# A change to a kernel

A Trainium2 kernel in raw Bass for eight cores. Each change is traced through the code before it is run; then its result is given, and at the end why.

## The inputs

From the reference program:

~~~python
kernel_name = 'mk_conv_preact_d2_conv_nchw384_r4_d43596'
_drawn_inputs = setup_inputs
def setup_inputs(seed: int=0):
    np.random.seed(seed)
    _w = jnp.asarray
    def _rec_inputs():
        import jax
        import jax.numpy as jnp
        _gk = jax.random.key(seed)
        x = -0.0001538 + 1 * jax.random.normal(jax.random.fold_in(_gk, 1), (16, 96, 32, 32), jnp.float32)
        return x
    x = _rec_inputs()
    def _L0_conv_setup():
        import jax, jax.numpy as jnp
        import numpy as np
        B, C, H, W = (16, 96, 32, 32)
        NUM_HEADS = 8
        HEAD_DIM = C // NUM_HEADS
        SCALE = HEAD_DIM ** (-0.5)
        key = jax.random.key(seed)
        k0, k1, k2, k3 = jax.random.split(key, 4)
        s = 0.02
        return {'x': jax.random.normal(k0, (B, C, H, W), dtype=jnp.float32), 'w_qkv': jax.random.normal(k1, (3 * C, C), dtype=jnp.float32) * s, 'w_proj': jax.random.normal(k2, (C, C), dtype=jnp.float32) * s, 'b_proj': jax.random.normal(k3, (C,), dtype=jnp.float32) * s}
    _L0_conv_all = _L0_conv_setup()
    _L0_conv_in = {k: v for k, v in _L0_conv_all.items() if k in ('w_qkv', 'w_proj', 'b_proj')}
    del _L0_conv_all
    def _L1_conv_setup():
        import jax, jax.numpy as jnp
        import numpy as np
        B, C, H, W = (32, 96, 28, 28)
        E, HID, K = (4, 96, 2)
        key = jax.random.key(seed)
        ks = jax.random.split(key, 5)
        x = jax.random.normal(ks[0], (B, C, H, W), jnp.float32)
        gate_w = jax.random.normal(ks[1], (C, E), jnp.float32) * 0.02
        gate_b = jnp.zeros((E,), jnp.float32)
        w1 = jax.random.normal(ks[2], (E, HID, C), jnp.float32) * 0.02
        b1 = jnp.zeros((E, HID), jnp.float32)
        w2 = jax.random.normal(ks[3], (E, C, HID), jnp.float32) * 0.02
        b2 = jnp.zeros((E, C), jnp.float32)
        return {'x': x, 'gate_w': gate_w, 'gate_b': gate_b, 'w1': w1, 'b1': b1, 'w2': w2, 'b2': b2}
    _L1_conv_all = _L1_conv_setup()
    _L1_conv_in = {k: v for k, v in _L1_conv_all.items() if k in ('gate_w', 'gate_b', 'w1', 'b1', 'w2', 'b2')}
    del _L1_conv_all
    return {'x': x, 'L0_conv_w_qkv': _L0_conv_in['w_qkv'], 'L0_conv_w_proj': _L0_conv_in['w_proj'], 'L0_conv_b_proj': _L0_conv_in['b_proj'], 'L1_conv_gate_w': _L1_conv_in['gate_w'], 'L1_conv_gate_b': _L1_conv_in['gate_b'], 'L1_conv_w1': _L1_conv_in['w1'], 'L1_conv_b1': _L1_conv_in['b1'], 'L1_conv_w2': _L1_conv_in['w2'], 'L1_conv_b2': _L1_conv_in['b2']}
def setup_inputs(seed=0):
    import zlib
    import numpy as np
    out = dict(_drawn_inputs(seed))
    spreads = {'L1_conv_gate_b': (0.0, 0.8), 'L1_conv_b1': (0.0, 0.324), 'L1_conv_b2': (0.0, 0.1)}
    factors = {'L0_conv_w_qkv': 8.0,
     'L0_conv_w_proj': 8.0,
     'L0_conv_b_proj': 3.049,
     'L1_conv_gate_w': 8.0}
    for name, (base, spread) in spreads.items():
        noise = np.random.default_rng([zlib.crc32(name.encode()), seed]).standard_normal(out[name].shape)
        drawn = base * np.exp(spread * noise) if base else spread * noise
        out[name] = jnp.asarray(drawn.astype(out[name].dtype))
    for name, factor in factors.items():
        out[name] = (out[name] * factor).astype(out[name].dtype)
    return out
~~~

## The kernel

This version passes the check below. Parts that the changes do not touch are left out, as marked.

~~~python
import struct
from contextlib import ExitStack
import concourse.bass as bass
from concourse import mybir
ALU = mybir.AluOpType
ACT = mybir.ActivationFunctionType
AX = mybir.AxisListType
F32 = mybir.dt.float32
BF16 = mybir.dt.bfloat16
I32 = mybir.dt.int32
CORES = 8
B, C, H, W = 16, 96, 32, 32
OWN = B // CORES
OTHERS = B - OWN
PASSES = OTHERS // OWN
N = H * W
NH, D = 8, 12
HG = 4
UNITS = NH // HG
GROUP = D * HG
SCALE = float(D) ** -0.5
P = 128
HALF = 512
HALVES = N // HALF
KT = N // P
QT = HALF // P
PARTS = 3
# ... lines 28 to 30 left out
VW = 32
LW = VW // UNITS
DW = NH * HALF // P
E, HID, K = 4, 96, 2
BLK = E * HID // P
# ... lines 36 to 40 left out
DURING_SEARCH = OWN
ROUNDS = 2 * OWN
STEPS = KT * UNITS * HALVES
ALL = OWN * STEPS
UNIT = KT
NUNITS = ALL // UNIT
HSTEPS = UNITS * KT
LEAD = 11
SLOTS = ALL + LEAD
SHARED = HG * QT
MAXIMA = tuple((u, 0, QT, UNIT * u) for u in range(NUNITS))
# ... lines 52 to 60 stand in the diff
def steps_end(m):
    _, _, tiles, first = MAXIMA[m]
    return first + tiles * UNIT // QT
def attended(slot):
    return slot - LEAD if slot >= LEAD else None
def searched(t):
    return SHARED + HG * (t - UNIT)
LATE = HG * (ALL - LEAD)
LATE_RING = (SC, SC + 1, SC + 2, MXB, MXB + 1, MXB + 2)
# ... lines 70 to 72 left out
    before = [n for n in range(i) if SCORE_BANKS[n] == SCORE_BANKS[i]]
# ... lines 74 to 87 left out
Y_BANKS = (MXB, MXB + 1, MXB + 2, ACC, MXB)
# ... lines 89 to 91 left out
def redo(b, what, half=None):
    return REDO * b + what if half is None else REDO * b + REDO_HALF + 6 * half + what
def misc_jobs(mixing):
    at = {}
    def put(slot, *job):
        at.setdefault(slot, []).append(job)
    for r in range(OWN):
        put(FIRST_MEANS + 2 * r, "mean", r)
# ... lines 100 to 106 stand in the diff
    put(NORM, "mean", OWN)
    put(GATE, "gate", 0)
    if mixing:
        for i, slot in enumerate(HIDDEN_SLOTS):
            put(slot, "hidden", i)
        put(TURN, "turn", 0)
    put(SLOTS, "den")
    put(SLOTS + 0.5, "inverse den")
    put(SLOTS + 1, "proj", OWN * HALVES - 1)
# ... lines 116 to 119 left out
        for half in range(HALVES):
# ... lines 121 to 124 left out
def wait(eng, sem, value):
    if value > 0:
        eng.wait_ge(sem, value)
def search_place(t, i):
    _, tile, tiles, first = MAXIMA[share(t)]
    h, r = divmod(HG * (t - first) + i, tiles * HALVES)
    return h, tile + r // HALVES, r % HALVES
def attention_mixture_kernel(nc, x, x_rest, wqk, wv, wp, gw, gb, w1, b1, w2, b2, b2_tiles, ident, gavg, spread_den,
                             one_row, expert_rows, out):
    with ExitStack() as ctx:
# ... lines 135 to 139 left out
        def sem(name):
            pass_sems.append(fixed(name))
            return pass_sems[-1]
        ps = ctx.enter_context(nc.psum_tensor("ps", [P, 8, HALF], F32))
        X = sb("X", [C, OWN, N])
        xn = sb("xn", [C, OWN, N])
        Qs = sb("Qs", [P, OWN, HALVES, UNITS, HG, HALF], BF16)
# ... lines 147 to 153 stand in the diff
        acc_sb = [sb(f"acc_sb{i}", [P, HALF]) for i in range(HALVES)]
        den = [sb(f"den{i}", [P, HALF]) for i in range(HALVES)]
        lc = [sb(f"lc{i}", [P, DW]) for i in range(HALVES)]
# ... lines 157 to 163 stand in the diff
        negm = [sb(f"negm{i}", [P, MR]) for i in range(2)]
        mts = sb("mts", [MR, P])
        mparts = sb("mparts", [MR, PARTS, P], BF16)
        identity = sb("identity", [P, P])
        gavg_sb = sb("gavg_sb", [C, C])
        wqk_sb = sb("wqk_sb", [C, 2, C])
# ... lines 170 to 180 left out
        ones = sb("ones", [P, P])
# ... lines 182 to 193 left out
        scale = sb("scale", [P, OWN, KT])
# ... lines 195 to 211 left out
        q_dram = nc.dram_tensor("q_scratch", (OWN, HALVES, PARTS, UNITS, D, HG * HALF), BF16).ap()
        k_dram = nc.dram_tensor("k_scratch", (OWN, PARTS, UNITS, D, HG * N), BF16).ap()
# ... lines 214 to 216 left out
        w_mean, w_qk, w_in = fixed("w_mean"), fixed("w_qk"), fixed("w_in")
# ... lines 218 to 223 left out
        queued, shifted = fixed("queued"), sem("shifted")
        saved, more_in, redone, stored_again = fixed("saved"), fixed("more_in"), fixed("redone"), fixed("stored_again")
        x_in = [[sem(f"x_in{b}{i}") for i in range(HALVES)] for b in range(OWN)]
        chain_v, chain_p = sem("chain_v"), sem("chain_p")
        gn_in, gn_lg, gn_sd, gn_out = sem("gn_in"), sem("gn_lg"), sem("gn_sd"), sem("gn_out")
# ... lines 229 to 238 stand in the diff
        misc_ready, misc_out = sem("misc_ready"), sem("misc_out")
        mx_ready, max_done, negm_ready = sem("mx_ready"), sem("max_done"), sem("negm_ready")
        mparts_ready = sem("mparts_ready")
        mrow_in = [sem(f"mrow_in{i}") for i in range(2)]
        st_ready, exp_done, pv_done, acc_out = sem("st_ready"), sem("exp_done"), sem("pv_done"), sem("acc_out")
        lc_in, rl_ready, r_out, l_in = sem("lc_in"), sem("rl_ready"), sem("r_out"), sem("l_in")
        den_ready, on_ready = sem("den_ready"), sem("on_ready")
        first_spread, first_spread_out = sem("first_spread"), sem("first_spread_out")
        h_xn, e_in, e_out = sem("h_xn"), sem("e_in"), sem("e_out")
        scale_ready, cnt_in = sem("scale_ready"), sem("cnt_in")
        hid_ready, hid_out = sem("hid_ready"), sem("hid_out")
# ... lines 250 to 262 stand in the diff
        block = ctx.enter_context(nc.Block())
# ... lines 264 to 279 stand in the diff
                sp.wait_ge(q_out[b][half], q_stored(b, half))
                for c in range(PARTS):
                    sp.dma_start(Qs[c * PARTS * D:(c + 1) * PARTS * D, b, half, g].rearrange("p h n -> p (h n)"),
                                 q_dram[b, half, :, g].rearrange("k d n -> d k n")).then_inc(q_in[b][half][g], 16)
            def place_max(m):
                u, tile, tiles, _ = MAXIMA[m]
                b, half, g = unit(u)
                for k in range(PARTS):
                    sp.wait_ge(mparts_ready, PARTS * m + k + 1)
                    sp.dma_start(Qs[PAIRS + k:PAIRS + k + 1, b, half, g, :, tile * P:(tile + tiles) * P],
                                 mparts[0:HG * tiles, k, :]).then_inc(mrow_in[m % 2], 16)
            def collect_den(hh):
                half = hh % HALVES
                sp.wait_ge(acc_out, hh + 1)
                sp.dma_start(lc[half][:], acc_sb[half][D:P:LW, :]).then_inc(lc_in, 16)
            def spread_den_rows(hh):
                half = hh % HALVES
                sp.wait_ge(rl_ready, hh + 1)
                sp.dma_start(r_dram[half].rearrange("h (c w) -> (h c) w", w=DW), lc[half][:]).then_inc(r_out, 16)
# ... lines 299 to 330 stand in the diff
                todo[3 * UNIT + 1] = [(load_image_parts, 1)]
                for slot in sorted(todo):
# ... lines 333 to 339 stand in the diff
                    load_q(0, half, g)
            def store_image(qk):
                sp.wait_ge(parts_ready, PARTS * (qk + 1))
                if qk == 0:
                    for half in range(HALVES):
                        store_q(1, half)
                else:
                    for k in range(PARTS):
                        store_k(1, k)
# ... lines 349 to 356 left out
            def load_image(b, src):
                for half in range(HALVES):
                    cols = slice(half * HALF, (half + 1) * HALF)
# ... lines 360 to 402 left out
        def _(pe):
            def run_pass(mixing):
                jobs, number = misc_jobs(mixing)
                def turn(*job):
                    wait(pe, misc_out, number[job])
                def mean(r):
# ... lines 409 to 411 left out
                    turn("mean", r)
                    pe.matmul(ps[0:C, MISC, 0:GRP * HALVES * 6], same[:],
                              placed[:, r].rearrange("c t k -> c (t k)"), start=True, stop=True).then_inc(misc_ready, 1)
                def keep_warm(n, bank):
                    for _ in range(n):
                        pe.matmul(ps[:, bank, :], warm[:, 0:P], warm[:, P:], start=True, stop=True)
                def project_pad(qk, half, i):
# ... lines 419 to 449 stand in the diff
                    turn("v", b, i)
                    n = KT // 2
                    for k in range(n):
                        kt = i * n + k
                        mm = pe.matmul(ps[:, MISC, k * C:(k + 1) * C], xn[:, b, kt * P:(kt + 1) * P], wv_sb[:],
                                       start=True, stop=True)
                    mm.then_inc(misc_ready, 1)
# ... lines 457 to 465 stand in the diff
                    rows = HG * MAXIMA[m][2]
                    pe.wait_ge(negm_ready, m + 1)
                    turn("max", m)
                    pe.transpose(ps[0:rows, MISC, 0:P], negm[m % 2][:, 0:rows], identity[:]).then_inc(misc_ready, 1)
                def proj(hh):
# ... lines 471 to 473 left out
                    pe.matmul(ps[0:C, MISC, :], wp_sb[:], on[hh % HALVES][:],
                              start=True, stop=True).then_inc(misc_ready, 1)
                def den_():
                    pe.wait_ge(acc_out, OWN * HALVES)
                    turn("den")
                    for q in range(QT):
                        mm = pe.matmul(ps[:, MISC, q * NH:(q + 1) * NH], acc_sb[1][:, q * P:(q + 1) * P],
                                       spread_sb[:, 0:P:LW], start=True, stop=True)
                    mm.then_inc(misc_ready, 1)
                def inverse_den():
                    pe.wait_ge(den_ready, 1)
                    turn("inverse den")
                    for q in range(QT):
                        mm = pe.matmul(ps[:, MISC, q * P:(q + 1) * P], den_rows[:, q * P:(q + 1) * P], identity[:],
                                       start=True, stop=True)
                    mm.then_inc(misc_ready, 1)
                def gate(b):
                    turn("gate", b)
                    for t in range(KT):
                        if t % QT == 0:
                            pe.wait_ge(h_xn, HALVES * b + t // QT + 1)
                        mm = pe.matmul(ps[:, MISC, t * E:(t + 1) * E], xn[:, b, t * P:(t + 1) * P], gw_sb[:],
# ... lines 496 to 541 left out
                def do_jobs(slot):
                    for job in jobs.get(slot, ()):
                        does[job[0]](*job[1:])
                def score_t(a, j):
                    m = share(a)
                    u, tile, tiles, first = MAXIMA[m]
# ... lines 548 to 558 left out
                    elif searched is not None:
                        pe.wait_ge(max_done, searched + 1)
                    for n in range(QT // tiles):
                        kt = (a - first) * (QT // tiles) + n
                        mm = pe.matmul(ps[:, bank, n * queries:(n + 1) * queries],
                                       Ks[0:ROWS, b, g, j, kt * P:(kt + 1) * P],
                                       Qs[0:ROWS, b, half, g, j, tile * P:tile * P + queries], start=True, stop=True)
                    mm.then_inc(st_ready, 1)
                def score_m(t, i):
                    u, tile, tiles, first = MAXIMA[share(t)]
                    b, half, g = unit(u)
                    h, qt, kh = search_place(t, i)
                    m = searched(t) + i
# ... lines 572 to 578 stand in the diff
                def prob_v(a, part):
                    u, tile, tiles, first = MAXIMA[share(a)]
                    b, half, g = unit(u)
                    queries = tiles * P
                    several = QT // tiles
                    todo = {1: (0,), 2: (1,), 3: (2, 3)}[part] if several == QT else (0,) if part == (2 if a < LATE // HG else 3) else ()
# ... lines 585 to 592 stand in the diff
                        pe.wait_ge(exp_done, HG * (a + 1))
                    for n in todo:
                        kt = (a - first) * several + n
                        for j in range(HG):
                            mm = pe.matmul(ps[VW * j:VW * (j + 1), ACC, tile * P:tile * P + queries],
                                           V[b][:, kt, HG * g + j, :], probs[:, a % 2, j, n * queries:(n + 1) * queries],
                                           start=a % HSTEPS == 0 and n == 0, stop=a % HSTEPS == HSTEPS - 1)
                        if n == several - 1:
                            mm.then_inc(pv_done, 1)
                for bank in PAD_BANKS:
                    keep_warm(2, bank)
                keep_warm(2, MXB)
                do_jobs(FIRST_MEANS)
                keep_warm(8, MXB)
                project_pad(0, 0, 0)
# ... lines 608 to 628 stand in the diff
                        pe.wait_ge(second_out, len(PIECES))
                    for j in range(HG):
                        if a is not None:
                            score_t(a, j)
                        if slot < ALL:
                            score_m(slot, j)
                        if a and j:
# ... lines 636 to 641 stand in the diff
                for j in range(1, HG):
                    prob_v(ALL - 1, j)
                done, spreads = 0, 0
                for slot, more, halves, idle in TAIL:
                    do_jobs(slot)
                    if mixing:
                        for n in range(done, done + more):
# ... lines 649 to 677 left out
            with pe.If(done == 0):
# ... lines 679 to 684 left out
                for b in range(OWN):
# ... lines 686 to 688 left out
                    for half in range(HALVES):
# ... lines 690 to 704 left out
                        for q in range(QT):
                            mm = pe.matmul(ps[0:C, MXB + 1, q * P:(q + 1) * P], b2_tiles_sb[:, half * QT + q], coef_t[:],
# ... lines 707 to 709 left out
        def _(act):
            def run_pass(mixing):
                jobs, number = misc_jobs(mixing)
                def left(*job):
                    act.wait_ge(misc_ready, number[job] + 1)
                def deviation(r):
                    it = slice(r, r + 1)
                    act.wait_ge(misc_out, number["mean", r] + 1)
                    nc.scalar.activation(lg[:, it], mv[:, r, 1:2], ACT.Ln, bias=eps[:]).then_inc(gn_lg, 1)
                    act.wait_ge(gn_lg, r + 1)
                    nc.scalar.activation(sc[:, it], lg[:, it], ACT.Exp, scale=-0.5).then_inc(gn_sd, 1)
                def v(b, i):
# ... lines 722 to 725 left out
                    src = ps[:, MISC, 0:n * C].rearrange("p (k h d) -> p k h d", k=n, d=D)
                    for g in range(UNITS):
                        heads = slice(HG * g, HG * (g + 1))
                        ins = nc.scalar.copy(V[b][:, i * n:(i + 1) * n, heads, LW * g:LW * g + D], src[:, :, heads, :])
                    ins.then_inc(misc_out, 1)
# ... lines 731 to 737 stand in the diff
                    rows = HG * MAXIMA[m][2]
                    left("max", m)
                    wait(act, mparts_ready, PARTS * m)
                    nc.scalar.copy(mts[0:rows], ps[0:rows, MISC, 0:P]).then_inc(misc_out, 1)
                def turn_(b):
                    left("turn", b)
                    nc.scalar.copy(scale_t[:, b], ps[0:KT, MISC, 0:P]).then_inc(misc_out, 1)
                def spread(b, half):
                    left("spread", b, half)
                    nc.scalar.copy(scale_c[:, b, half * HALF:(half + 1) * HALF], ps[0:C, MISC, :]).then_inc(misc_out, 1)
                does = {"v": v, "max": max_, "turn": turn_, "spread": spread}
                def do_jobs(slot):
                    for job in jobs.get(slot, ()):
                        if job[0] in does:
                            does[job[0]](*job[1:])
# ... lines 753 to 758 left out
                def copy_acc(hh):
                    act.wait_ge(pv_done, HSTEPS * (hh + 1))
# ... lines 761 to 803 stand in the diff
                        if a is not None and a < ALL:
                            if j == 0:
                                wait(act, pv_done, a - 1)
                            if a == 0 and j == 0:
                                act.wait_ge(max_done, SHARED)
                            act.wait_ge(st_ready, HG * a + j + 1)
                            nc.scalar.activation(probs[:, a % 2, j, :], ps[:, SCORE_BANKS[HG * a + j], :], ACT.Exp,
                                                 scale=SCALE).then_inc(exp_done, 1)
# ... lines 812 to 853 left out
            with act.If(done == 0):
# ... lines 855 to 859 left out
                for b in range(OWN):
                    act.wait_ge(redone, redo(b, REDO_COPY))
                    nc.scalar.copy(coef_t[:], ps[0:E * KT, MISC, 0:P]).then_inc(redone, 1)
                    for half in range(HALVES):
                        cols = slice(half * HALF, (half + 1) * HALF)
# ... lines 865 to 870 left out
        def _(dve):
            def over_e(v):
                return v.unsqueeze(2).broadcast_to([P, KT, E])
            def run_pass(mixing):
                jobs, number = misc_jobs(mixing)
# ... lines 876 to 880 left out
                def left(*job):
                    dve.wait_ge(misc_ready, number[job] + 1)
                def item_stats(r, half):
                    return nc.vector.bn_stats(stats[:, r, half, :], X[:, r % OWN, half * HALF:(half + 1) * HALF])
                def gather(r):
                    if r == 0:
                        dve.wait_ge(place_in, 16)
                    nc.vector.tensor_tensor(
                        placed[:, r], stats[:, r].rearrange("c h k -> c (h k)").unsqueeze(1).broadcast_to([C, GRP, HALVES * 6]),
                        place[:].unsqueeze(2).broadcast_to([C, GRP, HALVES * 6]), ALU.mult).then_inc(gn_in, 1)
                def mean(r):
                    it = slice(r, r + 1)
                    left("mean", r)
# ... lines 894 to 900 stand in the diff
                    dve.wait_ge(gn_sd, r + 1)
                    link(nc.vector.scalar_tensor_tensor(out=nt[:, it], in0=sc[:, it], scalar=var[:, it], in1=sc[:, it],
                                                        op0=ALU.mult, op1=ALU.mult))
                    link(nc.vector.tensor_scalar(nt[:, it], nt[:, it], -0.5, 1.5, ALU.mult, ALU.add))
                    link(nc.vector.tensor_tensor(sc[:, it], sc[:, it], nt[:, it], ALU.mult))
                    nc.vector.scalar_tensor_tensor(out=bi[:, it], in0=mv[:, r, 0:1], scalar=-1.0, in1=sc[:, it],
                                                   op0=ALU.mult, op1=ALU.mult).then_inc(gn_out, 1)
                    dve.wait_ge(gn_out, r + 1)
                def normalise(r, half):
# ... lines 910 to 927 stand in the diff
                    b, half = divmod(hh, HALVES)
                    cols = slice(half * HALF, (half + 1) * HALF)
                    left("proj", hh)
                    nc.vector.tensor_tensor(X[:, b, cols], ps[0:C, MISC, :], X[:, b, cols], ALU.add).then_inc(misc_out, 1)
                    dve.wait_ge(misc_out, number["proj", hh] + 1)
# ... lines 933 to 939 left out
                def den_():
                    left("den")
                    nc.vector.reciprocal(den_t[:], ps[:, MISC, 0:QT * NH]).then_inc(misc_out, 1)
                    dve.wait_ge(misc_out, number["den",] + 1)
# ... lines 944 to 1007 left out
                def count():
                    left("count")
                    nc.vector.tensor_scalar(raised[:], ps[:, MISC, 0:K * E], 0.5, None, ALU.is_gt).then_inc(misc_out, 1)
                    dve.wait_ge(misc_out, number["count",] + 1)
                does = {"mean": mean, "proj": proj, "den": den_,
                        "inverse den": inverse_den, "gate": gate, "hidden": hidden, "count": count}
                def do_jobs(slot):
                    for job in jobs.get(slot, ()):
                        if job[0] in does:
                            does[job[0]](*job[1:])
# ... lines 1018 to 1022 left out
                    gather(b)
                image_stats(0)
                do_jobs(FIRST_MEANS)
# ... lines 1026 to 1043 stand in the diff
                for slot in range(UNIT, SLOTS + 1):
                    if slot < ALL:
                        m = share(slot)
                        u, tile, tiles, _ = MAXIMA[m]
                        for i in range(HG):
                            n = searched(slot) + i
                            h, qt, kh = search_place(slot, i)
                            dve.wait_ge(mx_ready, n + 1)
                            nc.vector.tensor_reduce(hm[u % 2][:, h, qt, kh:kh + 1], ps[:, MXB + n % ROT, :],
                                                    AX.X, ALU.max).then_inc(max_done, 1)
                        if slot + 1 == steps_end(m):
                            dve.wait_ge(max_done, searched(slot + 1))
                            if m >= 2:
                                dve.wait_ge(misc_ready, number["max", m - 2] + 1)
# ... lines 1058 to 1113 left out
            with dve.If(done == 0):
# ... lines 1115 to 1127 left out
                for b in range(OWN):
# ... lines 1129 to 1137 left out
                    for half in range(HALVES):
                        cols = slice(half * HALF, (half + 1) * HALF)
# ... lines 1140 to 1146 left out
        def _(pool):
            def run_pass(mixing):
                jobs, number = misc_jobs(mixing)
# ... lines 1150 to 1154 left out
                def split(dst, src, done):
                    one = ones[0:src.shape[0], 0:1].broadcast_to(list(src.shape))
                    for i in range(PARTS - 1):
                        done[1] += 1
                        nc.gpsimd.tensor_tensor(dst[i], src, one, ALU.mult).then_inc(done[0], 1)
                        pool.wait_ge(done[0], done[1])
                        if i < PARTS - 2:
# ... lines 1162 to 1168 stand in the diff
                    if m:
                        pool.wait_ge(mrow_in[(m - 1) % 2], 16 * PARTS * ((m - 1) // 2 + 1))
                    split([mparts[0:rows, i, :] for i in range(PARTS)], mts[0:rows], max_parts)
                def split_qk(which):
                    pool.wait_ge(second_out, 2 if which == 1 else 4)
                    if which == 0:
# ... lines 1175 to 1182 stand in the diff
                    pool.wait_ge(l_in, 16 * (hh + 1))
                    if hh >= HALVES:
                        pool.wait_ge(misc_ready, number["proj", hh - HALVES] + 1)
                    nc.gpsimd.tensor_tensor(on[half][:], acc_sb[half][:], den[half][:], ALU.mult).then_inc(on_ready, 1)
                todo = {}
                for m in range(len(MAXIMA)):
# ... lines 1189 to 1205 stand in the diff
                    for do, which in todo[slot]:
                        do(which)
                if mixing:
                    for half in range(HALVES):
                        cols = slice(half * HALF, (half + 1) * HALF)
                        pool.wait_ge(y_out, half + 1)
                        nc.gpsimd.tensor_tensor(res[:, 0, cols], res[:, 0, cols], X[:, 0, cols], ALU.add).then_inc(res_ready[0], 1)
# ... lines 1213 to 1226 left out
            done = pool.value_load(complete[0:1, 0:1], min_val=0, max_val=1)
# ... lines 1228 to 1270 left out
    for core in range(CORES):
# ... lines 1272 to 1280 left out
~~~

## The check

Each version is built for the chip and then run in the instruction-level simulator with its race detector on. The run must end, and the outputs must be finite and agree with the reference within bounds. A version can fail by a data race, a semaphore race, a deadlock, NaN or inf, wrong values, a read of memory that it has not written, or a refusal by the build. The simulator fills memory that was never written with NaN and refuses most reads of bytes that still belong to an earlier tile.

## Change 1, to the kernel above

~~~diff
--- before.py
+++ after.py
@@ -52,9 +52,12 @@
 SC, MXB, ACC, MISC = 0, 3, 6, 7
 ROT = 3
 PAD_BANKS = (SC, SC + 1, SC + 2)
-PIECE_BANKS = (MXB + 2, ACC, ACC, ACC)
-SECOND_BANKS = (SC, SC + 1, SC + 2, ACC)
-SECOND = {UNIT: (0,), UNIT + 1: (1,), UNIT + 2: (2, 3)}
+RING = 4
+DIFFER_BANKS = (SC, SC + 1, SC + 2, MISC)
+HALF_BANKS = (MXB, MXB + 1, MXB + 2, ACC)
+LATER_BANK = SC
+SECOND_BANKS = (SC + 1, SC + 2, ACC, SC)
+SECOND = {UNIT: (0,), UNIT + 1: (1, 2), UNIT + 2: (3,)}
 FIRST_MEANS = -5
 def share(t):
     return max(m for m, (_, _, _, first) in enumerate(MAXIMA) if first <= t)
@@ -100,7 +103,7 @@
     for m in range(len(MAXIMA)):
         put(steps_end(m), "max", m)
     for i in range(2):
-        put(UNIT - 2 + i, "v", 0, i)
+        put(UNIT + i, "v", 0, i)
         put(UNIT + 1 + i, "v", 1, i)
     for hh in range(OWN * HALVES - 1):
         put(acc_slot(hh) + 8, "proj", hh)
@@ -147,7 +150,10 @@
         Ks = sb("Ks", [P, OWN, UNITS, HG, N], BF16)
         V = [sb(f"V{i}", [P, KT, NH, VW]) for i in range(OWN)]
         qkf = sb("qkf", [C, 2, N])
-        rest = qkf[:].rearrange("c w (i n) -> c (w i) n", n=HALF)
+        first = Qs[:, 1].rearrange("p i g h n -> p (i g h n)").bitcast(F32)
+        k_first, q0, kd = first[:, 0:N], first[:, N:N + HALF], first[:, N + HALF:2 * N]
+        k0, k1 = k_first[:, 0:HALF], k_first[:, HALF:N]
+        k_rest, q_rest = first[:, 2 * N:3 * N], first[:, 3 * N:3 * N + HALF]
         parts_all = sb("parts_all", [P, 2, PARTS, N], BF16)
         parts = parts_all[0:C]
         probs = sb("probs", [P, 2, HG, HALF])
@@ -157,7 +163,7 @@
         den_t = sb("den_t", [P, QT * NH])
         den_rows = sb("den_rows", [P, QT * P])
         on = [sb(f"on{i}", [P, HALF]) for i in range(HALVES)]
-        q0, k1, kd = on[0], den[0], den[1]
+        q_later = on[1][0:C]
         raise_by = probs[:].rearrange("p t h n -> p (t h) n")
         MR = HG * QT
         hm = [sb(f"hm{i}", [P, HG, QT, HALVES]) for i in range(2)]
@@ -229,10 +235,12 @@
         xn_first, xn_ready = [sem(f"xn_first{i}") for i in range(HALVES)], sem("xn_ready")
         pad_mm, q0_ready, k1_ready, kd_ready = sem("pad_mm"), sem("q0_ready"), sem("k1_ready"), sem("kd_ready")
         differ, raised_by = sem("differ"), sem("raised_by")
-        first_mm, first_hi, first_rest = sem("first_mm"), sem("first_hi"), sem("first_rest")
-        first_mid, first_mid_p, first_parts = sem("first_mid"), sem("first_mid_p"), sem("first_parts")
+        k0_ready, k_parts, q_parts = sem("k0_ready"), sem("k_parts"), sem("q_parts")
+        k_hi, k_sub, k_mid, q_hi, q_sub, q_mid = (
+            sem(n) for n in ("k_hi", "k_sub", "k_mid", "q_hi", "q_sub", "q_mid"))
+        later_mm, later_out, later_parts = sem("later_mm"), sem("later_out"), sem("later_parts")
         second_mm, second_out, parts_ready = sem("second_mm"), sem("second_out"), sem("parts_ready")
-        k_out = [[sem(f"k_out{b}{k}") for k in range(PARTS)] for b in range(OWN)]
+        k_out = [sem(f"k_out{b}") for b in range(OWN)]
         q_out = [[sem(f"q_out{b}{i}") for i in range(HALVES)] for b in range(OWN)]
         k_in = [[sem(f"k_in{b}{g}") for g in range(UNITS)] for b in range(OWN)]
         q_in = [[[sem(f"q_in{b}{i}{g}") for g in range(UNITS)] for i in range(HALVES)] for b in range(OWN)]
@@ -250,13 +258,14 @@
         y_ready, y_out = sem("y_ready"), sem("y_out")
         res_ready = [sem(f"res_ready{b}") for b in range(OWN)]
         PIECES = ((1, 0), (1, 1), (0, 0), (0, 1))
-        K_PIECES, Q_PIECES = (0, 1), (2, 3)
         WEIGHTS = ((wv_sb, wv), (identity, ident), (wp_sb, wp), (gw_sb, gw), (w1_sb, w1), (b1_sb, b1), (w2_sb, w2),
                    (b2_sb, b2), (spread_sb, spread_den), (one_row_sb, one_row))
         W_ALL = 16 * (len(WEIGHTS) + 1)
         WEIGHTS_MORE = ((expert_sb, expert_rows), (b2_tiles_sb, b2_tiles))
+        def k_stored(b):
+            return 16 * (HG if b == 0 else PARTS)
         def q_stored(b, half):
-            return 16 * PARTS if (b, half) == (0, 0) else 16
+            return 16 * HG if (b, half) == (0, 0) else 16
         def unit(u):
             b, i = divmod(u, HALVES * UNITS)
             return b, i // UNITS, i % UNITS
@@ -264,16 +273,18 @@
         @block.sync
         def _(sp):
             def store_k(b, k):
-                sp.dma_start(k_dram[b, k].rearrange("g d (h n) -> (g d h) n", n=N), parts[:, 1, k]).then_inc(
-                    k_out[b][k], 16)
-            def store_q_part(b, half, k):
-                sp.dma_start(q_dram[b, half, k].rearrange("g d (h n) -> (g d h) n", n=HALF),
-                             parts[:, 0, k, half * HALF:(half + 1) * HALF]).then_inc(q_out[b][half], 16)
+                sp.dma_start(k_dram[b, k].rearrange("g d (h n) -> (g d h) n", n=N), parts[:, 1, k]).then_inc(k_out[b], 16)
+            def store_k_first(j):
+                sp.dma_start(k_dram[0, :, :, :, j * N:(j + 1) * N].rearrange("k g d n -> (g d) k n"),
+                             parts_all[VW * j:VW * j + UNITS * D, 1]).then_inc(k_out[0], 16)
+            def store_q_first(j):
+                sp.dma_start(q_dram[0, 0, :, :, :, j * HALF:(j + 1) * HALF].rearrange("k g d n -> (g d) k n"),
+                             parts_all[VW * j:VW * j + UNITS * D, 0, :, 0:HALF]).then_inc(q_out[0][0], 16)
             def store_q(b, half):
                 sp.dma_start(q_dram[b, half].rearrange("k g d (h n) -> (g d h) k n", n=HALF),
                              parts[:, 0, :, half * HALF:(half + 1) * HALF]).then_inc(q_out[b][half], 16)
             def load_k(b, g, k):
-                sp.wait_ge(k_out[b][k], 16)
+                sp.wait_ge(k_out[b], k_stored(b))
                 sp.dma_start(Ks[k * PARTS * D:(k + 1) * PARTS * D, b, g].rearrange("p h n -> p (h n)"),
                              k_dram[b, k, g].unsqueeze(1).broadcast_to([D, PARTS, HG * N])).then_inc(k_in[b][g], 16)
             def load_q(b, half, g):
@@ -299,32 +310,28 @@
                 sp.wait_ge(r_out, 16 * (hh + 1))
                 sp.dma_start(den[half][:], r_dram[half].unsqueeze(1).broadcast_to([NH, LW, HALF])).then_inc(l_in, 16)
             def run_pass():
-                sp.wait_ge(first_hi, len(K_PIECES))
-                store_k(0, 0)
-                sp.wait_ge(first_mid, len(K_PIECES))
-                store_k(0, 1)
-                sp.wait_ge(first_hi, len(K_PIECES) + 1)
-                store_q_part(0, 0, 0)
-                sp.wait_ge(first_parts, len(K_PIECES))
-                store_k(0, 2)
-                sp.wait_ge(first_mid_p, 1)
-                store_q_part(0, 0, 1)
+                sp.wait_ge(k_hi, 1)
+                sp.wait_ge(k_mid, 1)
+                sp.wait_ge(k_parts, 1)
+                for j in range(HG):
+                    store_k_first(j)
+                sp.wait_ge(q_hi, 1)
+                sp.wait_ge(q_mid, 1)
+                sp.wait_ge(q_parts, 1)
+                for j in range(HG):
+                    store_q_first(j)
                 sp.wait_ge(key_ones, 1)
-                for k in range(PARTS):
-                    load_k(0, 1, k)
-                sp.wait_ge(first_parts, len(K_PIECES) + 1)
-                store_q_part(0, 0, 2)
-                load_q(0, 0, 1)
-                for k in range(PARTS):
-                    load_k(0, 0, k)
-                load_q(0, 0, 0)
+                for g in (1, 0):
+                    for k in range(PARTS):
+                        load_k(0, g, k)
+                    load_q(0, 0, g)
                 todo = {}
                 for m in range(len(MAXIMA)):
                     todo.setdefault(steps_end(m) + 0.5, []).append((place_max, m))
                 for hh in range(OWN * HALVES - 1):
                     todo.setdefault(acc_slot(hh) + 0.6, []).append((collect_den, hh))
                     todo.setdefault(acc_slot(hh) + 3.6, []).append((spread_den_rows, hh))
-                todo[UNIT] = [(store_half, 1), (load_half, 1)]
+                todo[UNIT + 1] = [(store_half, 1), (load_half, 1)]
                 todo[2 * UNIT + 1] = [(store_image, 0)]
                 todo[2 * UNIT + 2] = [(load_image_parts, 0)]
                 todo[3 * UNIT] = [(store_image, 1)]
@@ -333,7 +340,7 @@
                     for do, which in todo[slot]:
                         do(which)
             def store_half(half):
-                sp.wait_ge(first_parts, len(PIECES))
+                sp.wait_ge(later_parts, PARTS)
                 store_q(0, half)
             def load_half(half):
                 for g in range(UNITS):
@@ -419,31 +426,30 @@
                     pe.wait_ge(w_qk, 16)
                     pe.wait_ge(xn_first[half], 1)
                     for j in range(HG):
-                        mm = pe.matmul(ps[VW * j:VW * j + D, PAD_BANKS[i], :], wqk_sb[:, qk, j:GROUP:HG],
+                        mm = pe.matmul(ps[VW * j:VW * j + UNITS * D, PAD_BANKS[i], :], wqk_sb[:, qk, j:C:HG],
                                        xn[:, 0, half * HALF:(half + 1) * HALF], start=True, stop=True)
                     mm.then_inc(pad_mm, 1)
-                def project_first(i):
-                    which, half = PIECES[i]
-                    if i in Q_PIECES:
-                        pe.wait_ge(first_rest, i)
-                    pe.matmul(ps[0:C, PIECE_BANKS[i], :], wqk_sb[:, which, :], xn[:, 0, half * HALF:(half + 1) * HALF],
-                              start=True, stop=True).then_inc(first_mm, 1)
                 def difference(n):
                     qt, j = divmod(n, HG)
                     if n == 0:
                         pe.wait_ge(q0_ready, 1)
                         pe.wait_ge(k1_ready, 1)
+                        pe.wait_ge(k0_ready, 1)
                         pe.wait_ge(kd_ready, 1)
-                    wait(pe, raised_by, n - ROT + 1)
-                    pe.matmul(ps[:, SC + n % ROT, :], q0[VW * j:VW * j + D, qt * P:(qt + 1) * P],
+                    if DIFFER_BANKS[n % RING] == MISC and n < RING:
+                        pe.wait_ge(misc_out, number["mean", 1] + 1)
+                    wait(pe, raised_by, n - RING + 1)
+                    pe.matmul(ps[:, DIFFER_BANKS[n % RING], :], q0[VW * j:VW * j + D, qt * P:(qt + 1) * P],
                               kd[VW * j:VW * j + D, :], start=True, stop=True).then_inc(differ, 1)
                 def score_half(n):
                     qt, j = divmod(n, HG)
-                    if MXB + n % ROT == PIECE_BANKS[0] and n < ROT:
-                        pe.wait_ge(first_rest, 1)
-                    wait(pe, max_done, n - ROT + 1)
-                    pe.matmul(ps[:, MXB + n % ROT, :], q0[VW * j:VW * j + D, qt * P:(qt + 1) * P],
+                    wait(pe, max_done, n - RING + 1)
+                    pe.matmul(ps[:, HALF_BANKS[n % RING], :], q0[VW * j:VW * j + D, qt * P:(qt + 1) * P],
                               k1[VW * j:VW * j + D, :], start=True, stop=True).then_inc(mx_ready, 1)
+                def project_later():
+                    pe.wait_ge(raised_by, SHARED)
+                    pe.matmul(ps[0:C, LATER_BANK, :], wqk_sb[:, 0, :], xn[:, 0, HALF:N],
+                              start=True, stop=True).then_inc(later_mm, 1)
                 def v(b, i):
                     if b == 1:
                         pe.wait_ge(xn_ready, 1)
@@ -457,9 +463,10 @@
                 def project_second(i):
                     which, half = PIECES[i]
                     pe.wait_ge(xn_ready, 1)
-                    if i == 0:
-                        pe.wait_ge(raised_by, SHARED)
-                        pe.wait_ge(first_rest, len(PIECES))
+                    if SECOND_BANKS[i] == ACC:
+                        pe.wait_ge(max_done, SHARED)
+                    elif SECOND_BANKS[i] == LATER_BANK:
+                        pe.wait_ge(later_out, 1)
                     pe.matmul(ps[0:C, SECOND_BANKS[i], :], wqk_sb[:, which, :], xn[:, 1, half * HALF:(half + 1) * HALF],
                               start=True, stop=True).then_inc(second_mm, 1)
                 def max_(m):
@@ -572,7 +579,10 @@
                     if t % UNIT == 0 and i == 0:
                         pe.wait_ge(k_in[b][g], 16 * PARTS)
                         pe.wait_ge(q_in[b][half][g], 16 * PARTS)
-                    wait(pe, max_done, m - ROT + 1)
+                    if m < SHARED + ROT:
+                        pe.wait_ge(max_done, SHARED - RING + m % ROT + 1)
+                    else:
+                        pe.wait_ge(max_done, m - ROT + 1)
                     pe.matmul(ps[:, MXB + m % ROT, :], Qs[0:PAIRS, b, half, g, h, qt * P:(qt + 1) * P],
                               Ks[0:PAIRS, b, g, h, kh * HALF:(kh + 1) * HALF],
                               start=True, stop=True).then_inc(mx_ready, 1)
@@ -585,8 +595,6 @@
                     if part == 1:
                         if a % STEPS == 0:
                             pe.wait_ge(misc_out, number["v", b, 1] + 1)
-                        if a == 0:
-                            pe.wait_ge(first_rest, len(PIECES))
                         if a % HSTEPS == 0:
                             wait(pe, acc_out, a // HSTEPS)
                     if todo:
@@ -608,21 +616,13 @@
                 project_pad(1, 1, 1)
                 do_jobs(FIRST_MEANS + 2)
                 project_pad(1, 0, 2)
-                for i in K_PIECES:
-                    project_first(i)
                 for n in range(SHARED + 2):
-                    if n == 5:
-                        project_first(2)
-                    if n == 10:
-                        project_first(3)
-                    if n == 13:
-                        pe.wait_ge(w_in, W_ALL)
-                        do_jobs(UNIT - 2)
                     if n < SHARED:
                         difference(n)
                     if n >= 2:
                         score_half(n - 2)
-                do_jobs(UNIT - 1)
+                project_later()
+                pe.wait_ge(w_in, W_ALL)
                 for slot in range(UNIT, SLOTS):
                     a = attended(slot)
                     if a == 0:
@@ -636,6 +636,8 @@
                             prob_v(a - 1, j)
                         if j == 2:
                             do_jobs(slot)
+                        if a is None:
+                            keep_warm(2, SECOND_BANKS[SECOND[slot][-1]])
                     for i in SECOND.get(slot, ()):
                         project_second(i)
                 keep_warm(3, SCORE_BANKS[HG * (ALL - 1) - 1])
@@ -731,7 +733,6 @@
                 def second_qk(i):
                     which, half = PIECES[i]
                     act.wait_ge(second_mm, i + 1)
-                    act.wait_ge(first_parts, len(PIECES))
                     nc.scalar.copy(qkf[:, which, half * HALF:(half + 1) * HALF], ps[0:C, SECOND_BANKS[i], :]).then_inc(
                         second_out, 1)
                 def max_(m):
@@ -761,43 +762,38 @@
                     wait(act, on_ready, hh - 1)
                     nc.scalar.copy(acc_sb[hh % HALVES][:], ps[:, ACC, :]).then_inc(acc_out, 1)
                 deviation(0)
-                def first_mid_part(i):
-                    which, half = PIECES[i]
-                    act.wait_ge(first_rest, i + 1)
-                    nc.scalar.copy(parts[:, which, 1, half * HALF:(half + 1) * HALF], rest[:, i]).then_inc(first_mid, 1)
-                def first_hi_part(i):
-                    which, half = PIECES[i]
-                    act.wait_ge(first_mm, i + 1)
-                    nc.scalar.copy(parts[:, which, 0, half * HALF:(half + 1) * HALF],
-                                   ps[0:C, PIECE_BANKS[i], :]).then_inc(first_hi, 1)
                 def raise_(n):
                     act.wait_ge(differ, n + 1)
                     wait(act, max_done, n - 2 * HG + 1)
-                    nc.scalar.activation(raise_by[:, n % (2 * HG)], ps[:, SC + n % ROT, :], ACT.Relu).then_inc(raised_by, 1)
+                    nc.scalar.activation(raise_by[:, n % (2 * HG)], ps[:, DIFFER_BANKS[n % RING], :],
+                                         ACT.Relu).then_inc(raised_by, 1)
                 act.wait_ge(gn_out, 1)
                 nc.scalar.activation(xn[:, 0, HALF:N], X[:, 0, HALF:N], ACT.Identity, bias=bi[:, 0:1],
                                      scale=sc[:, 0:1]).then_inc(xn_first[1], 1)
                 act.wait_ge(pad_mm, 2)
-                nc.scalar.copy(k1[:], ps[:, PAD_BANKS[1], :]).then_inc(k1_ready, 1)
+                nc.scalar.copy(k1, ps[:, PAD_BANKS[1], :]).then_inc(k1_ready, 1)
                 deviation(1)
-                first_hi_part(0)
-                first_hi_part(1)
-                raise_(0)
-                first_mid_part(0)
-                raise_(1)
-                first_mid_part(1)
-                for n in range(2, SHARED):
+                act.wait_ge(kd_ready, 1)
+                nc.scalar.copy(k0, ps[:, PAD_BANKS[2], :]).then_inc(k0_ready, 1)
+                act.wait_ge(k0_ready, 1)
+                act.wait_ge(k1_ready, 1)
+                nc.scalar.copy(parts_all[:, 1, 0], k_first).then_inc(k_hi, 1)
+                for n in range(SHARED):
                     raise_(n)
-                    if n == 4:
-                        first_hi_part(2)
-                    if n == 8:
-                        first_hi_part(3)
-                    if n == SHARED - 2:
-                        do_jobs(UNIT - 2)
+                    if n == 0:
+                        act.wait_ge(q0_ready, 1)
+                        nc.scalar.copy(parts_all[:, 0, 0, 0:HALF], q0).then_inc(q_hi, 1)
+                    if n == 3:
+                        act.wait_ge(k_sub, 1)
+                        nc.scalar.copy(parts_all[:, 1, 1], k_rest).then_inc(k_mid, 1)
+                    if n == 5:
+                        act.wait_ge(q_sub, 1)
+                        nc.scalar.copy(parts_all[:, 0, 1, 0:HALF], q_rest).then_inc(q_mid, 1)
+                act.wait_ge(later_mm, 1)
+                nc.scalar.copy(q_later, ps[0:C, LATER_BANK, :]).then_inc(later_out, 1)
                 act.wait_ge(gn_out, 2)
                 nc.scalar.activation(xn[:, 1, :], X[:, 1, :], ACT.Identity, bias=bi[:, 1:2],
                                      scale=sc[:, 1:2]).then_inc(xn_ready, 1)
-                do_jobs(UNIT - 1)
                 for slot in range(UNIT, SLOTS + 1):
                     a = attended(slot)
                     for j in range(HG):
@@ -894,7 +890,7 @@
                     nc.vector.bn_aggr(mv[:, r], ps[0:C, MISC, 0:GRP * HALVES * 6]).then_inc(misc_out, 1)
                     dve.wait_ge(misc_out, number["mean", r] + 1)
                     link(nc.vector.tensor_scalar(var[:, it], mv[:, r, 1:2], EPS, None, ALU.add))
-                    if r != DURING_SEARCH:
+                    if r not in (1, DURING_SEARCH):
                         inverse(r)
                 def inverse(r):
                     it = slice(r, r + 1)
@@ -910,18 +906,12 @@
                     cols = slice(half * HALF, (half + 1) * HALF)
                     return nc.vector.tensor_scalar(xn[:, r % OWN, cols], X[:, r % OWN, cols], sc[:, r:r + 1],
                                                    bi[:, r:r + 1], ALU.mult, ALU.add)
-                def first_rest_of(i):
-                    which, half = PIECES[i]
-                    dve.wait_ge(first_hi, i + 1)
-                    nc.vector.tensor_tensor(rest[:, i], ps[0:C, PIECE_BANKS[i], :],
-                                            parts[:, which, 0, half * HALF:(half + 1) * HALF],
-                                            ALU.subtract).then_inc(first_rest, 1)
                 def largest(n):
                     qt, j = divmod(n, HG)
                     dve.wait_ge(raised_by, n + 1)
                     dve.wait_ge(mx_ready, n + 1)
                     tile_ = raise_by[:, n % (2 * HG)]
-                    nc.vector.tensor_tensor_reduce(out=tile_, in0=ps[:, MXB + n % ROT, :], in1=tile_, scale=1.0,
+                    nc.vector.tensor_tensor_reduce(out=tile_, in0=ps[:, HALF_BANKS[n % RING], :], in1=tile_, scale=1.0,
                                                    scalar=LEAST, op0=ALU.add, op1=ALU.max,
                                                    accum_out=hm[0][:, j, qt, 0:1]).then_inc(max_done, 1)
                 def proj(hh):
@@ -1026,18 +1016,14 @@
                 normalise(0, 0).then_inc(xn_first[0], 1)
                 image_stats(1)
                 dve.wait_ge(pad_mm, 1)
-                nc.vector.tensor_copy(q0[:], ps[:, PAD_BANKS[0], :]).then_inc(q0_ready, 1)
+                nc.vector.tensor_copy(q0, ps[:, PAD_BANKS[0], :]).then_inc(q0_ready, 1)
                 do_jobs(FIRST_MEANS + 2)
                 dve.wait_ge(pad_mm, 3)
                 dve.wait_ge(k1_ready, 1)
-                nc.vector.tensor_tensor(kd[:], ps[:, PAD_BANKS[2], :], k1[:], ALU.subtract).then_inc(kd_ready, 1)
-                first_rest_of(0)
-                first_rest_of(1)
-                for qt in range(QT):
-                    for j in range(HG):
-                        largest(HG * qt + j)
-                    if qt < len(Q_PIECES):
-                        first_rest_of(Q_PIECES[qt])
+                nc.vector.tensor_tensor(kd, ps[:, PAD_BANKS[2], :], k1, ALU.subtract).then_inc(kd_ready, 1)
+                inverse(1)
+                for n in range(SHARED):
+                    largest(n)
                 dve.wait_ge(max_done, SHARED)
                 nc.vector.tensor_scalar(negm[0][:].rearrange("p (h t) -> p h t", h=HG), hm[0][:, :, :, 0], -1.0, None,
                                         ALU.mult).then_inc(negm_ready, 1)
@@ -1162,7 +1148,7 @@
                             link(nc.gpsimd.tensor_tensor(src, src, dst[i], ALU.subtract))
                     done[1] += 1
                     nc.gpsimd.tensor_tensor(dst[PARTS - 1], src, dst[PARTS - 2], ALU.subtract).then_inc(done[0], 1)
-                max_parts, qk_parts = [mparts_ready, 0], [parts_ready, 0]
+                max_parts, qk_parts, half_parts = [mparts_ready, 0], [parts_ready, 0], [later_parts, 0]
                 def split_max(m):
                     rows = HG * MAXIMA[m][2]
                     pool.wait_ge(misc_out, number["max", m] + 1)
@@ -1175,8 +1161,7 @@
                         for half in range(HALVES):
                             pool.wait_ge(q_out[0][half], q_stored(0, half))
                     else:
-                        for k in range(PARTS):
-                            pool.wait_ge(k_out[0][k], 16)
+                        pool.wait_ge(k_out[0], k_stored(0))
                     split([parts[:, which, i, :] for i in range(PARTS)], qkf[:, which], qk_parts)
                 def normalise_out(hh):
                     half = hh % HALVES
@@ -1189,17 +1174,21 @@
                     todo.setdefault(steps_end(m), []).append((split_max, m))
                 for hh in range(OWN * HALVES - 1):
                     todo.setdefault(acc_slot(hh) + 7.5, []).append((normalise_out, hh))
-                for i, (which, half) in enumerate(PIECES):
+                def first_sub(rest, src, hi, ready, done):
+                    pool.wait_ge(ready, 1)
+                    nc.gpsimd.tensor_tensor(rest, src, hi, ALU.subtract).then_inc(done, 1)
+                def first_lo(lo, rest, mid, ready, done):
+                    pool.wait_ge(ready, 1)
+                    nc.gpsimd.tensor_tensor(lo, rest, mid, ALU.subtract).then_inc(done, 1)
+                def split_later(half):
+                    pool.wait_ge(later_out, 1)
                     cols = slice(half * HALF, (half + 1) * HALF)
-                    if i in K_PIECES:
-                        pool.wait_ge(first_mid, i + 1)
-                    else:
-                        pool.wait_ge(first_rest, i + 1)
-                        nc.gpsimd.tensor_tensor(parts[:, which, 1, cols], rest[:, i],
-                                                ones[0:C, 0:1].broadcast_to([C, HALF]), ALU.mult).then_inc(first_mid_p, 1)
-                        pool.wait_ge(first_mid_p, i - len(K_PIECES) + 1)
-                    nc.gpsimd.tensor_tensor(parts[:, which, 2, cols], rest[:, i], parts[:, which, 1, cols],
-                                            ALU.subtract).then_inc(first_parts, 1)
+                    split([parts[:, 0, i, cols] for i in range(PARTS)], q_later, half_parts)
+                first_sub(k_rest, k_first, parts_all[:, 1, 0], k_hi, k_sub)
+                first_sub(q_rest, q0, parts_all[:, 0, 0, 0:HALF], q_hi, q_sub)
+                first_lo(parts_all[:, 1, 2], k_rest, parts_all[:, 1, 1], k_mid, k_parts)
+                first_lo(parts_all[:, 0, 2, 0:HALF], q_rest, parts_all[:, 0, 1, 0:HALF], q_mid, q_parts)
+                todo[UNIT + 1] = [(split_later, 1)]
                 todo[UNIT + 2] = [(split_qk, 0)]
                 todo[2 * UNIT + 2] = [(split_qk, 1)]
                 for slot in sorted(todo):
~~~

### Trace

1. Hunks in order.
   - Constants: `RING = 4`, `DIFFER_BANKS` = (0,1,2,7), `HALF_BANKS` = (3,4,5,6), `LATER_BANK` = 0, `SECOND_BANKS` = (1,2,6,0), `SECOND` regrouped.
   - `v` jobs of image 0 move from slots UNIT-2, UNIT-1 to UNIT, UNIT+1.
   - `rest` goes; `first`, an F32 view of `Qs[:, 1]`, holds `k_first`, `q0`, `kd`, `k_rest`, `q_rest`; `q_later` is `on[1][0:C]`.
   - Semaphores: `k_out` becomes one per image; `k_hi` to `q_parts` and `later_*` are new.
   - SP: first stores per head, loads after them, `store_half` at UNIT+1.
   - PE: padded projection widened to 24 rows, rings of 4, `project_later`, new waits in `score_m` and `project_second`, warm matmuls in the slots.
   - ACT, DVE, Pool: splits of the padded K and Q replace the split of the pieces.

2. Sizes. KT=8, UNIT=8, QT=4, SHARED=16, UNITS=2, HG=4, D=12. `Qs[:,1]` per partition is 2*2*4*512 = 8192 BF16 = 16384 bytes = 4096 F32. `first` uses k_first 0..1023, q0 1024..1535, kd 1536..2047, k_rest 2048..3071, q_rest 3072..3583. It fits with no overlap. Slice `N + HALF:2 * N` is 512 wide.

3. Padded projection: `ps[VW * j:VW * j + UNITS * D, ...]` writes partitions 32j..32j+23, with `wqk_sb[:, qk, j:C:HG]` giving 96/4 = 24 columns. Earlier `j:GROUP:HG` with GROUP 48 gave 12, so columns were ordered (g d h): column g*48+d*4+h. The stride-4 pick from 0..95 gives rows (g d), g first. `store_k_first(j)` writes `k_dram[0, :, :, :, j*N:(j+1)*N]` as "(g d) k n" from 24 partitions: consistent with "g d (h n)". The first 12 rows are g=0, so `difference` still uses unit g=0. Does `MAXIMA[0]` belong to g=0? `unit(0)` gives (0, 0, 0), yes.

4. Rows 24..31 of each 32-group of banks 0..2: `nc.vector.tensor_copy(q0, ps[:, PAD_BANKS[0], :])` reads all 128 partitions. Are they unwritten? `for bank in PAD_BANKS: keep_warm(2, bank)` writes `ps[:, bank, :]` over `warm[:, 0:P]`, 128 rows, full 512 columns, before. Finite if `warm` is filled, as it was read that way before. The column tiles write with start=True, each quadrant its own. This closes on the keep_warm line.

5. `kd` reads `PAD_BANKS[2]` minus `k1`; then ACT: `act.wait_ge(kd_ready, 1)` before reading bank 2 into `k0`, so the same-bank read by two engines is ordered. `k0_ready`, `k1_ready` waits precede the copy `parts_all[:, 1, 0] <- k_first` (128 partitions, 1024 wide). Fine. Image halves: project_pad(0,0,0) Q half 0, (1,1,1) K half 1, (1,0,2) K half 0. `k0` is columns 0..511, `k1` 512..1023: correct. Wait for xn_first is in the function.

6. ACT order against others: raise_(0) waits `differ` 1, whose PE waits are q0, k1, k0, kd ready; all are incremented before ACT reaches raise_(0). `deviation(1)` on ACT waits misc_out of mean 1, DVE. DVE: q0 copy, do_jobs(FIRST_MEANS+2) with mean(1), now without `inverse(1)`, so DVE does not wait `gn_sd` there; then pad_mm 3, k1_ready, kd, then `inverse(1)` waiting `gn_sd` 2. ACT issues deviation(1) before `kd_ready` wait. No cycle: DVE kd needs pad_mm 3 and k1_ready, both earlier. PE runs mean 1 before project_pad(1,0,2). The move also lets kd come sooner. `inverse(DURING_SEARCH)` is r=2, separate; its caller is not printed but `r not in (1, DURING_SEARCH)` still excludes it. `var[:, it]` was linked before. `gn_out` order 1, 2 holds.

7. Is `link` visibility across inverse(1) sound? `link` appears to wait on a chain semaphore; its body is unprinted. Other uses rely on it in sequence.

8. Difference ring. Banks 0,1,2,7. n=0 writes bank 0 after q0_ready (reader of bank 0 done), n=1 bank 1 after k1_ready, n=2 bank 2 after kd_ready and k0_ready. n=3 bank 7 with `misc_out` of mean 1 +1. Then n≥4 waits raised_by n-3: n=4 needs raised_by≥1, bank 0 reader n=0. Right. Semaphore raised_by is ACT only.
   Score ring: banks 3,4,5,6; n=4 waits max_done 1. Bank 3 was last written by PE keep_warm(8, MXB), same engine. Bank 6 has no earlier reader visible. Fine.

9. `raise_by` is `probs`, 8 slots; `wait max_done n-7`: n=8 waits 1. Good. DVE `largest` waits raised_by and mx_ready. The PE loop: difference(n) runs ahead of score_half(n-2). difference(4) needs raise(0), ACT. ACT raise(8) needs largest(0), which needs score_half(0), issued after difference(2). No cycle. ACT extra waits inside: after raise(3) waits `k_sub`, by Pool after k_hi; after raise(5) waits `q_sub`, by Pool after q_hi (ACT after raise(0)). Pool order k_sub, q_sub, k_parts(k_mid), q_parts. Pool is acyclic with ACT. What precedes on Pool is unprinted (presumably fills), plus key_ones.

10. Pool operands: `k_rest` (F32, SBUF) = k_first - parts BF16. `first_lo(parts lo, k_rest, mid)`; waits `k_mid` 1, where ACT waited `k_sub`; transitive. All SBUF, 128 partitions. Legal. Do rows 24..31 matter? Not stored.
   Same-engine Pool: elementwise, and ordered via semaphores.

11. SP: waits k_hi, k_mid, k_parts then 4 stores, each +16 on k_out[0] = 64 = `16 * HG`. Shape: `parts_all[32j:32j+24, 1]` is (24,3,1024); DRAM "k g d n -> (g d) k n": (g d) merges, stride g = D*HG*N, d = HG*N, mergeable. q likewise. Q waits 64 = q_stored(0,0). load_q waits that, with three DMAs of 16 = 48 = 16*PARTS. `load_k` waits `k_out[b]` for k_stored: image 1 has 3*16=48. Good. Do q_in counts hold? Unchanged.
   Is there a race between four stores and semaphore sharing? Waits only on the total.

12. Overwrites of `first`: `Qs[:, 1]` is filled by load_q(1,...), in load_image_parts at 2*UNIT+2, or perhaps ones rows by some early fill. `place_max` writes rows PAIRS.. of Qs for b=1 later. Is Qs[:,1] memset initially anywhere, or are its padding rows? Rows: PAIRS = 108 presumably, ROWS = 111; score_t reads `Qs[0:ROWS]`. All those rows come from load_q and place_max, so nothing constant is clobbered; `key_ones` is for Ks. Ordering of load_q(1) after readers of `first`: q0/kd/k1 readers are PE differences and halves. load_q(1) waits q_out[1], after parts_ready, after Pool split_qk, after second_out (ACT, after raise 15). PE reads of q0 and k1 by score_half: second_mm 0 follows score_half(15) on PE in order, and ACT second_qk waits second_mm; PE matmuls complete in order. Pool reads: same engine earlier with SP having waited k_parts/q_parts. ACT and DVE reads: ACT in order with waits on differ; closed. kd covered.
   On the next pass, `run_pass` may be repeated under a flag? The first pass's late reads of Qs[:,1] by PE versus ACT/DVE writes of `first` in the next pass would need a barrier; `pass_sems` suggests a clear with a barrier between passes, though those lines are left out.

13. `q_later` = on[1][0:C]: ACT writes after later_mm; Pool split_later subtracts in place; SP store_q(0,1) reads parts after later_parts 3. `on[1]` is next written by Pool normalise_out(1), behind split_qk(0)'s wait on `q_out[0][1]`, whose store SP issues after later_parts 3. But do rows 96.. or `on` need initialisation? Full write by multiply. Did `split` cover three increments on later_parts? PARTS-1 multiplies plus last = 3. Yes.

14. split_later overwrites `parts[:, 0, i, 512:1024]`, i.e. columns never in store_q_first (0:HALF). No conflict. store_q(0,1) gives 16 = q_stored(0,1). split_qk(0) (q) waits q_out[0][0] 64 and q_out[0][1] 16. K: `which == 1` waits k_out[0] 64. In image 1 `parts` rows 0..95 of K overwritten after that.
   Pool's todo: `todo[UNIT + 1] = [(split_later, 1)]`. split_max m=0 sits at steps_end(0) = 0 + 4*8/4 = 8 = UNIT for QT tiles. No collision with UNIT+1 if MAXIMA has only multiples of 8. SP: place_max at 8.5, store_half at 9, collect_den fractional. Fine; formerly at UNIT it preceded place_max(0), now follows.

15. place_max(0) on SP waits mparts_ready, from the max job at slot 8, needing PE slot 8's do_jobs at j==2, after score_m(8,0..2). score_m(8) waits k_in/q_in for unit 1 (g=1), loaded. PE at slot 8 also has job v(0,0): turn order. jobs.get(8): "max" put first, then "v 0 0"; at 9: v 0 1, v 1 0; numbers follow that order if numbering sorts by slot with insertion. v(1,i) waits xn_ready. ACT do_jobs likewise iterates. ACT position of do_jobs within the slot is unprinted.

16. Slot order deadlock check: score_m(8,0) m = SHARED = 16: `m < 19`: waits max_done 16-4+ (16%3=1)+1 = 14. Bank MXB+1=4, last half user n=13 (13%4=1), needs max_done≥14. m=17: 17%3=2, bank 5, n=14, wait 15. m=18: bank 3, n=12, wait 13. m=19: wait 17, bank 4. All right.
   DVE: mx_ready count 17 = n+1 for n=16. Consistent.

17. project_second: slot 8: i=0 bank 1. Reader of bank 1: raise n=13; project_later's `raised_by` SHARED covers it on PE. i=1 bank 2, at slot 9, n=14: covered. i=2 bank 6: max_done 16. i=3 bank 0: later_out 1. At slot 10. `keep_warm(2, SECOND_BANKS[SECOND[slot][-1]])` runs for j 0..3 when a is None: a is None for slot<11, so slots 8, 9, 10; SECOND has keys 8,9,10, no KeyError. Slot 8 warms bank 1 before the project there: bank 1's reader raise(13) done via project_later. Slot 9 warms bank SECOND_BANKS[2]=6 before `project_second(2)`'s max_done wait: bank 6 readers are largest(3,7,11,15). Is max_done≥16 known on PE by then? score_m(8,3), m=19, waits 17 earlier at slot 8. Closed. Slot 10 warms SECOND_BANKS[3]=0: reader is ACT's `q_later` copy from bank 0, and the only later_out wait is in project_second(3), after the warm matmuls in slot 10.

18. Is bank 0's copy ordered before slot 10's warm by another chain? PE waits before it: slot 8's do_jobs max(0) turn and v(0,0) at bank 7. Slot 9's j==2 runs v(0,1), then v(1,0), which does `pe.wait_ge(xn_ready, 1)`. xn_ready is incremented by ACT's activation issued after the later_out copy; also project_second(0) at slot 8 waits xn_ready before. ACT is strict FIFO, and the two ACT instructions complete in order, so xn_ready implies the copy is done. Slot 8 end reaches project_second(0) `pe.wait_ge(xn_ready, 1)` before slots 9 and 10. Whether the detector accepts in-order engine completion: the kernel's other lines rest on the same, such as raised_by counts for several banks. Slot 8's warm on bank 1 needs no later_out.

19. Warm over pending data: in slot 9, warm bank 6 precedes project_second(1),(2); bank 2 (i=1) not warmed. Slot 10 warms bank 0 whereas bank 6 holds i=2 awaiting ACT. Slot 9 warms 6, not bank 1, which holds i=0. Good. First score_t at a=0, slot 11, banks 0..2: guard is line `if a == 0: pe.wait_ge(second_out, len(PIECES))`, which also covers ACC for prob_v(0), replacing the removed first_rest wait.

20. Bank 7: difference ring's last MISC user n=15, raised_by 16 waited in project_later before slot 8 jobs. But the misc job at slot 8: MISC free. Could a misc job fall between, on PE? None: the v jobs moved. Removed `first_parts` wait in ACT second_qk protected `rest` in qkf; rest no longer lives there. In second_qk, qkf is written first by these.

21. Timing of ACT's second_qk inside slots and v(0,*): prob_v(0) waits misc_out v(0,1). ACT slot order lines are left out for SECOND, driven by the same dict probably. PE slot 8 needs nothing from ACT's later. ACT at slot 8: max copy waits PE misc_ready; second_qk(0) waits second_mm 1, after; v(0,0) turn waits max copy by ACT within slot 8. ACT order jobs then second was already so with max at slot 8.
    Pool at slot 8 split_max waits max; split_later at 9 waits later_out; split_qk(1/0) at 10. SP store_half after place_max(0). load_half(1) waits q_out. No cycle; q loads for half 1 are needed at unit 2, slot 16.

22. w_in: wv_sb and identity used only from slot 8, after `pe.wait_ge(w_in, W_ALL)`. Closed. V zero columns unprinted, unchanged.

23. Forecast: all traced orderings hold. The riskiest access is the slot 10 warm on bank 0 against the `q_later` copy, closed by `pe.wait_ge(xn_ready, 1)` in project_second(0). The remaining doubt lies in the unprinted ACT slot loop and in the boundary between passes for `Qs[:, 1]`. A pass is expected.

Verdict before the run: it passes the check (chance of passing: 71 in 100).

### Result

The version passed the check.

## Why change 1 passed

A near version failed with a data race:

~~~text
PsumBankConflict: PSUM bank conflict (core 0): DVE READ(ps) and the earlier Activation READ(ps) both use PSUM bank 2, partitions 0-31, and nothing orders them: the earlier instruction is Activation instruction #10 and engine DVE is only synchronized with Activation instructions through #7.
Prior Instruction I-3827 : ACT TensorCopy wait:S[pad_mm]>=3 out=[dt.float32@Qs_set+4096:[[8192, 128], [1, 512]]] in=[dt.float32@ps_set+1024:[[4096, 128], [1, 512]]]  update:S[k0_ready]++1
[cut]
~~~

From that version to this one:

~~~diff
--- before.py
+++ after.py
@@ -774,5 +774,5 @@
                 nc.scalar.copy(k1, ps[:, PAD_BANKS[1], :]).then_inc(k1_ready, 1)
                 deviation(1)
-                act.wait_ge(pad_mm, 3)
+                act.wait_ge(kd_ready, 1)
                 nc.scalar.copy(k0, ps[:, PAD_BANKS[2], :]).then_inc(k0_ready, 1)
                 act.wait_ge(k0_ready, 1)
~~~

The easiest break is PSUM bank 2. After `project_pad(1, 0, 2)`, two engines read it: DVE in `nc.vector.tensor_tensor(kd, ps[:, PAD_BANKS[2], :], k1, ALU.subtract)` and ACT in `nc.scalar.copy(k0, ps[:, PAD_BANKS[2], :])`. ACT's `act.wait_ge(kd_ready, 1)` keeps them apart, since DVE raises `kd_ready` on finishing its read.

The near version waited `pad_mm` 3 there, the same count that releases DVE's `dve.wait_ge(pad_mm, 3)`. Both readers could then start together. The message names the pair: DVE READ(ps) against I-3827, which carries `wait:S[pad_mm]>=3`, reads `ps_set+1024` (2 × 512, bank 2) and updates `k0_ready`. DVE is synchronized with ACT only through #7, likely the `k1` copy awaited through `k1_ready`, while the `k0` copy is #10.

The rule is in the message and in the Trainium skill (PSUM — Partial Sum Buffer): two engines on one bank and quadrant collide, reads against reads included, and colliding readers mostly get wrong data. The near version on a chip: not run. The new wait closes no cycle, because `kd` needs only `pad_mm` 3 and `k1_ready`, and ACT issues the `k1` copy and `deviation(1)` earlier.

The trace in hindsight. The forecast was right. Step 5 decided it, naming the `kd_ready` wait as ordering "the same-bank read by two engines"; step 6 showed no cycle. Step 23 nevertheless ranked the slot 10 warm matmul on bank 0 as riskiest.

Step 21 is false in "split_qk(1/0) at 10": slot 10 is `UNIT + 2` and holds only `split_qk, 0`; `split_qk, 1` is at `2 * UNIT + 2`, slot 18.

Steps 15 and 18 give the order of the two `v` jobs at slot 9 wrongly: the loop puts `v` 1 0 there at i = 0 and `v` 0 1 at i = 1, so `v(1, 0)` comes first. Nothing turns on it, because `project_second(0)` has already waited for `xn_ready` at slot 8.

Step 7 rested on the unprinted `link`, step 4 on the fill of `warm`, step 12 on `PAIRS`, `ROWS` and the pass boundary, steps 15 and 21 on ACT's unprinted slot loop. The pass settles these only for what the simulator's run executed.

To carry over. When a change adds a second engine's read of a PSUM bank and quadrant, check that one reader is ordered after the other's completion, by a wait on its semaphore or through a chain of waits; a wait by both on the producing matmul alone leaves the two reads unordered.
